# Masked eight-head cross attention with output projection, residual and layer norm

A Trainium2 kernel in raw Bass, and a series of changes to it. Each change is traced through the code, then its result is given.

The kernel folds `Wq` with `Wk` and `Wv` with `Wo` per head and runs 32 steps, four head pairs for each of eight batches. TensorE forms scores, transposes, context and output products in eight PSUM banks. Each `F32R` operand is split into a high part by ScalarE and a remainder by VectorE. VectorE also finds row maxima and does the layer norm except for `rstd`, ScalarE does the exponentials, GpSimd normalises the probabilities and forms `rstd`, and SP issues all loads and stores. The engines run step t and the tail of step t - 1 interleaved, and counting semaphores that are never reset order every hand-over.

## The reference

~~~python
import numpy as np
import jax
import jax.numpy as jnp
def _softmax(x, axis=-1):
    return jax.nn.softmax(x, axis=axis)
def _gelu(x):
    return jax.nn.gelu(x, approximate=True)
def _silu(x):
    return jax.nn.silu(x)
def _sigmoid(x):
    return jax.nn.sigmoid(x)
def _layernorm(x, axis=-1, eps=1e-05):
    m = jnp.mean(x, axis=axis, keepdims=True)
    v = jnp.var(x, axis=axis, keepdims=True)
    return (x - m) / jnp.sqrt(v + eps)
def _scatter_add(tgt, idx, src, axis=0):
    return tgt.at[idx].add(src)
def _segment_sum(src, seg, n):
    return jax.ops.segment_sum(src, seg, n)
kernel_name = 'mk_xattn_seq_d1_seqx_r4_bcb896'
def setup_inputs(seed: int=0):
    np.random.seed(seed)
    _w = jnp.asarray
    def _rec_inputs():
        import jax
        import jax.numpy as jnp
        _rk = jax.random.key(seed)
        x = -0.0009896 + 1 * jax.random.normal(jax.random.fold_in(_rk, 1), (8, 256, 256), jnp.float32)
        _lenS = 256 - jax.random.randint(jax.random.fold_in(_rk, 7), (8,), 0, max(1, 256 // 4) + 1, jnp.int32)
        _lenS2 = 256 - jax.random.randint(jax.random.fold_in(_rk, 8), (8,), 0, max(1, 256 // 4) + 1, jnp.int32)
        _ctx_768P = jax.random.normal(jax.random.fold_in(_rk, 11), (8, 16, 192), jnp.float32)
        _ctx_768c = jax.random.dirichlet(jax.random.fold_in(_rk, 511), 0.3 * jnp.ones((16,), jnp.float32), (8, 256))
        _ctx_768t = jnp.einsum('bsk,bkd->bsd', _ctx_768c, _ctx_768P)
        _ctx_768t = _ctx_768t * jax.lax.rsqrt(jnp.mean(jnp.square(_ctx_768t)) + 1e-12) * 0.953939
        ctx_768 = 0.00095986 + 0.999812 * (_ctx_768t + 0.3 * jax.random.normal(jax.random.fold_in(_rk, 611), (8, 256, 192), jnp.float32))
        _validS = jnp.arange(256)[None, :] < _lenS[:, None]
        _validS2 = jnp.arange(256)[None, :] < _lenS2[:, None]
        _causal = jnp.tril(jnp.ones((256, 256), dtype=bool))
        mask_BxS2_if1 = jnp.where(jnp.ones((8, 256), dtype=bool), 1, 0).astype(jnp.int32)
        return (x, ctx_768, mask_BxS2_if1)
    x, ctx_768, mask_BxS2_if1 = _rec_inputs()
    def _L0_xattn_setup():
        import jax, jax.numpy as jnp
        import numpy as np
        import math
        H = 8
        D = 256
        D_I = 256
        D_L = 192
        EPS = 1e-05
        key = jax.random.key(seed)
        ks = jax.random.split(key, 8)
        B, NQ, NK = (8, 196, 128)
        img_embed = jax.random.normal(ks[0], (B, NQ, D_I), dtype=jnp.float32)
        sent_embed = jax.random.normal(ks[1], (B, NK, D_L), dtype=jnp.float32)
        atten_mask = jnp.ones((B, NK), dtype=jnp.int32)
        Wq = jax.random.normal(ks[2], (D_I, H * D), dtype=jnp.float32) * (1.0 / math.sqrt(D_I))
        Wk = jax.random.normal(ks[3], (D_L, H * D), dtype=jnp.float32) * (1.0 / math.sqrt(D_L))
        Wv = jax.random.normal(ks[4], (D_L, H * D), dtype=jnp.float32) * (1.0 / math.sqrt(D_L))
        Wo = jax.random.normal(ks[5], (H * D, D_I), dtype=jnp.float32) * (1.0 / math.sqrt(H * D))
        gamma = jnp.ones((D_I,), dtype=jnp.float32)
        beta = jnp.zeros((D_I,), dtype=jnp.float32)
        return {'img_embed': img_embed, 'sent_embed': sent_embed, 'atten_mask': atten_mask, 'Wq': Wq, 'Wk': Wk, 'Wv': Wv, 'Wo': Wo, 'gamma': gamma, 'beta': beta}
    _L0_xattn_all = _L0_xattn_setup()
    _L0_xattn_in = {k: v for k, v in _L0_xattn_all.items() if k in ('Wq', 'Wk', 'Wv', 'Wo', 'gamma', 'beta')}
    del _L0_xattn_all
    return {'x': x, 'ctx_768': ctx_768, 'mask_BxS2_if1': mask_BxS2_if1, 'L0_xattn_Wq': _L0_xattn_in['Wq'], 'L0_xattn_Wk': _L0_xattn_in['Wk'], 'L0_xattn_Wv': _L0_xattn_in['Wv'], 'L0_xattn_Wo': _L0_xattn_in['Wo'], 'L0_xattn_gamma': _L0_xattn_in['gamma'], 'L0_xattn_beta': _L0_xattn_in['beta']}
def reference(x, ctx_768, mask_BxS2_if1, L0_xattn_Wq, L0_xattn_Wk, L0_xattn_Wv, L0_xattn_Wo, L0_xattn_gamma, L0_xattn_beta):
    import jax
    import jax.numpy as jnp
    def _L0_xattn_ref(img_embed, sent_embed, atten_mask, Wq, Wk, Wv, Wo, gamma, beta):
        import jax, jax.numpy as jnp
        import numpy as np
        import math
        H = 8
        D = 256
        D_I = 256
        D_L = 192
        EPS = 1e-05
        B = img_embed.shape[0]
        Q = (img_embed @ Wq).reshape(B, -1, H, D).transpose(0, 2, 1, 3)
        K = (sent_embed @ Wk).reshape(B, -1, H, D).transpose(0, 2, 1, 3)
        V = (sent_embed @ Wv).reshape(B, -1, H, D).transpose(0, 2, 1, 3)
        score = jnp.einsum('bhqd,bhkd->bhqk', Q, K) / math.sqrt(D)
        mask = (atten_mask != 0)[:, None, None, :]
        score = jnp.where(mask, score, -jnp.inf)
        attn = jax.nn.softmax(score, axis=-1)
        ctx = jnp.einsum('bhqk,bhkd->bqhd', attn, V).reshape(B, -1, H * D)
        out = ctx @ Wo + img_embed
        mu = jnp.mean(out, axis=-1, keepdims=True)
        var = jnp.var(out, axis=-1, keepdims=True)
        return (out - mu) * jax.lax.rsqrt(var + EPS) * gamma + beta
    x = _L0_xattn_ref(x, ctx_768, mask_BxS2_if1, L0_xattn_Wq, L0_xattn_Wk, L0_xattn_Wv, L0_xattn_Wo, L0_xattn_gamma, L0_xattn_beta)
    return x
_drawn_inputs = setup_inputs
def setup_inputs(seed=0):
    import zlib
    import numpy as np
    out = dict(_drawn_inputs(seed))
    spreads = {'L0_xattn_gamma': (1.0, 0.2), 'L0_xattn_beta': (0.0, 0.1)}
    factors = {}
    for name, (base, spread) in spreads.items():
        noise = np.random.default_rng([zlib.crc32(name.encode()), seed]).standard_normal(out[name].shape)
        drawn = base * np.exp(spread * noise) if base else spread * noise
        out[name] = jnp.asarray(drawn.astype(out[name].dtype))
    for name, factor in factors.items():
        out[name] = (out[name] * factor).astype(out[name].dtype)
    return out
~~~

## The kernel

This version passes the check below.

~~~python
from contextlib import ExitStack
import numpy as np
import concourse.bass as bass
from concourse import mybir
F32 = mybir.dt.float32
F32R = mybir.dt.float32r
I32 = mybir.dt.int32
ALU = mybir.AluOpType
ACT = mybir.ActivationFunctionType
P = 128
B = 8
S = 256
KV = 256
H = 8
D = 256
DI = 256
DL = 192
EPS = 1e-5
SCALE = 1.0 / D ** 0.5
UP = DL - P
PAIRS = H // 2
STEPS = B * PAIRS
QT = S // P
KT = KV // P
IT = DI // P
DT = D // P
PW = 2 * P + 2 * UP
MASKED = -3.0e38
def attention_kernel(nc, xT, x, ctxT, ctx, mask, wqT, wkT, wvT, wo, gamma, beta, out):
    es = ExitStack()
    with es:
        def sb(name, shape, dt=F32):
            return es.enter_context(nc.sbuf_tensor(name, shape, dt))
        def bank(name, shape):
            return es.enter_context(nc.psum_tensor(name, shape, F32))
        def sem(name):
            return es.enter_context(nc.semaphore(name))
        wq_raw = sb("wq_raw", [P, H * DT, DI])
        wk_raw = sb("wk_raw", [P, H * DT, DL])
        wv_raw = sb("wv_raw", [P, H * DT, DL])
        wo_raw = sb("wo_raw", [P, H * DT, DI])
        A_hi = sb("A_hi", [P, IT, PAIRS * PW], F32R)
        A_lo = sb("A_lo", [P, IT, PAIRS * PW], F32R)
        CL_hi = sb("CL_hi", [P, H, DI], F32R)
        CL_lo = sb("CL_lo", [P, H, DI], F32R)
        CU_hi = sb("CU_hi", [P, PAIRS, DI], F32R)
        CU_lo = sb("CU_lo", [P, PAIRS, DI], F32R)
        gamma_sb = sb("gamma_sb", [P, DI])
        beta_sb = sb("beta_sb", [P, DI])
        ident = sb("ident", [P, P])
        eps_col = sb("eps_col", [P, QT])
        power_col = sb("power_col", [P, QT])
        xT_raw = sb("xT_raw", [P, IT, S])
        xT_hi = sb("xT_hi", [P, IT, S], F32R)
        xT_lo = sb("xT_lo", [P, IT, S], F32R)
        ctxT_raw = sb("ctxT_raw", [P, 2, KV])
        ctxT_hi = sb("ctxT_hi", [P, 2, KV], F32R)
        ctxT_lo = sb("ctxT_lo", [P, 2, KV], F32R)
        ctx_raw = sb("ctx_raw", [P, KT, DL])
        ctxL_hi = sb("ctxL_hi", [P, KT, P], F32R)
        ctxL_lo = sb("ctxL_lo", [P, KT, P], F32R)
        ctxU_hi = sb("ctxU_hi", [P, KT, 3 * UP], F32R)
        ctxU_lo = sb("ctxU_lo", [P, KT, 3 * UP], F32R)
        mask_raw = sb("mask_raw", [P, KV], I32)
        mask_low = sb("mask_low", [P, KV])
        mask_bias = sb("mask_bias", [P, KV])
        x_res = sb("x_res", [P, QT, DI])
        gL_hi = sb("gL_hi", [P, 2, S], F32R)
        gL_lo = sb("gL_lo", [P, 2, S], F32R)
        gU = sb("gU", [P, 2, S], F32R)
        neg_scores = sb("neg_scores", [P, 2 * QT, KV])
        neg_max = sb("neg_max", [P, 2 * QT])
        probs = sb("probs", [P, 2 * QT, KV])
        row_sum = sb("row_sum", [P, 2 * QT])
        inv_sum = sb("inv_sum", [P, 2 * QT])
        pT_hi = sb("pT_hi", [P, KT, 2, S], F32R)
        pT_lo = sb("pT_lo", [P, KT, 2, S], F32R)
        tL_hi = sb("tL_hi", [P, 2, S], F32R)
        tL_lo = sb("tL_lo", [P, 2, S], F32R)
        tU_hi = sb("tU_hi", [P, S], F32R)
        tU_lo = sb("tU_lo", [P, S], F32R)
        y = sb("y", [P, QT, DI])
        y_scaled = sb("y_scaled", [P, QT, DI])
        y_out = sb("y_out", [P, QT, DI])
        stats = sb("stats", [P, QT, 6])
        mean_var = sb("mean_var", [P, QT, 2])
        var_eps = sb("var_eps", [P, QT])
        rstd = sb("rstd", [P, QT])
        score_bank = [bank("score_bank0", [P, QT, KV]), bank("score_bank1", [P, QT, KV])]
        pT_bank = [bank("pT_bank0", [P, KT, S]), bank("pT_bank1", [P, KT, S])]
        tL_bank = bank("tL_bank", [P, 2, S])
        tU_bank = bank("tU_bank", [P, 2, S])
        gL_bank = bank("gL_bank", [P, 2, S])
        out_bank = bank("out_bank", [P, QT, DI])
        gU_bank = score_bank[1]
        fold_banks = [pT_bank[0], pT_bank[1], tL_bank, tU_bank]
        q_weights_in = [sem(f"q_weights_in{j}") for j in range(PAIRS)]
        o_weights_in = [sem(f"o_weights_in{j}") for j in range(PAIRS)]
        affine_in = sem("affine_in")
        xT_in = sem("xT_in")
        ctxT_in = sem("ctxT_in")
        ctx_in = sem("ctx_in")
        mask_in = sem("mask_in")
        x_res_in = sem("x_res_in")
        out_stored = sem("out_stored")
        constants = sem("constants")
        pads_zeroed = sem("pads_zeroed")
        A_product = sem("A_product")
        A_hi_done = sem("A_hi_done")
        A_split = sem("A_split")
        C_product = sem("C_product")
        C_hi_done = sem("C_hi_done")
        C_split = sem("C_split")
        xT_hi_done = sem("xT_hi_done")
        xT_split = sem("xT_split")
        ctxT_hi_done = sem("ctxT_hi_done")
        ctxT_split = sem("ctxT_split")
        ctx_hi_done = sem("ctx_hi_done")
        ctx_split = sem("ctx_split")
        mask_lowered = sem("mask_lowered")
        mask_ready = sem("mask_ready")
        g_product = sem("g_product")
        g_hi_done = sem("g_hi_done")
        g_split = sem("g_split")
        scores_done = sem("scores_done")
        max_done = sem("max_done")
        exp_done = sem("exp_done")
        inv_done = sem("inv_done")
        probs_done = sem("probs_done")
        pT_done = sem("pT_done")
        pT_hi_done = sem("pT_hi_done")
        pT_split = sem("pT_split")
        t_product = sem("t_product")
        t_hi_done = sem("t_hi_done")
        t_split = sem("t_split")
        out_product = sem("out_product")
        y_done = sem("y_done")
        stats_done = sem("stats_done")
        mean_done = sem("mean_done")
        var_eps_done = sem("var_eps_done")
        rstd_done = sem("rstd_done")
        y_scaled_done = sem("y_scaled_done")
        y_out_done = sem("y_out_done")
        waits_passed = sem("waits_passed")
        block = es.enter_context(nc.Block())
        def batch_of(src, b):
            if isinstance(b, int):
                return src[b]
            return src[bass.ds(b, 1)].rearrange("o p a c -> p (o a) c")
        @block.sync
        def _(sp):
            def load_xT(b):
                sp.dma_start(xT_raw[:], batch_of(xT, b)).then_inc(xT_in, 16)
            def load_ctxT(b):
                sp.dma_start(ctxT_raw[:], batch_of(ctxT, b)).then_inc(ctxT_in, 16)
            def load_ctx(b):
                sp.dma_start(ctx_raw[:], batch_of(ctx, b)).then_inc(ctx_in, 16)
            def load_x_res(b):
                sp.dma_start(x_res[:], batch_of(x, b)).then_inc(x_res_in, 16)
            def load_mask(b):
                src = mask[b:b + 1] if isinstance(b, int) else mask[bass.ds(b, 1)]
                sp.dma_start(mask_raw[:], src.broadcast_to((P, KV))).then_inc(mask_in, 16)
            def store_out(b):
                sp.wait_ge(y_out_done, QT * b + QT)
                sp.dma_start(batch_of(out, b), y_out[:]).then_inc(out_stored, 16)
            per = 2 * DT
            for j in range(PAIRS):
                tiles = slice(j * per, (j + 1) * per)
                sp.dma_start(wk_raw[:, tiles], wkT[:, tiles]).then_inc(q_weights_in[j], 16)
                sp.dma_start(wq_raw[:, tiles], wqT[:, tiles]).then_inc(q_weights_in[j], 16)
                if j == 0:
                    load_xT(0)
            load_ctxT(0)
            load_mask(0)
            load_ctx(0)
            for j in range(PAIRS):
                tiles = slice(j * per, (j + 1) * per)
                sp.dma_start(wv_raw[:, tiles], wvT[:, tiles]).then_inc(o_weights_in[j], 16)
                sp.dma_start(wo_raw[:, tiles], wo[:, tiles]).then_inc(o_weights_in[j], 16)
            load_x_res(0)
            sp.dma_start(gamma_sb[:], gamma.broadcast_to((P, DI))).then_inc(affine_in, 16)
            sp.dma_start(beta_sb[:], beta.broadcast_to((P, DI))).then_inc(affine_in, 16)
            with sp.Fori(0, B - 1) as b:
                sp.wait_ge(xT_split, b + 1)
                load_xT(b + 1)
                sp.wait_ge(ctxT_split, b + 1)
                load_ctxT(b + 1)
                sp.wait_ge(mask_lowered, b + 1)
                load_mask(b + 1)
                sp.wait_ge(ctx_split, 2 * b + 2)
                load_ctx(b + 1)
                sp.wait_ge(y_done, b + 1)
                load_x_res(b + 1)
                store_out(b)
            store_out(B - 1)
            sp.wait_ge(out_stored, 16 * B)
        @block.tensor
        def _(pe):
            def split_products(into, pairs, first=True, last=True, shared=False):
                for n, (stationary, moving) in enumerate(pairs):
                    ins = nc.tensor.matmul(into, stationary, moving, start=first and n == 0,
                                           stop=last and n == len(pairs) - 1, skip_group_check=shared)
                return ins
            def fold_A(h):
                if h % 2 == 0:
                    pe.wait_ge(q_weights_in[h // 2], 32)
                if h >= len(fold_banks):
                    pe.wait_ge(A_split, 2 * (h - len(fold_banks)) + 2)
                dst = fold_banks[h % len(fold_banks)][:].rearrange("p a c -> p (a c)")
                for i in range(IT):
                    for d in range(DT):
                        ins = nc.tensor.matmul(dst[:, i * DL:(i + 1) * DL],
                                               wq_raw[:, h * DT + d, i * P:(i + 1) * P],
                                               wk_raw[:, h * DT + d, :], start=d == 0, stop=d == DT - 1)
                ins.then_inc(A_product, 1)
            def fold_C(j):
                pe.wait_ge(o_weights_in[j], 32)
                if j == 0:
                    pe.wait_ge(A_split, 2 * H)
                if j >= 2:
                    pe.wait_ge(C_split, 2 * (j - 2) + 2)
                lower, upper = fold_banks[2 * (j % 2)], fold_banks[2 * (j % 2) + 1]
                for hh in range(2):
                    h = 2 * j + hh
                    for d in range(DT):
                        ins = nc.tensor.matmul(lower[:, hh, :], wv_raw[:, h * DT + d, 0:P],
                                               wo_raw[:, h * DT + d, :], start=d == 0, stop=d == DT - 1)
                ins.then_inc(C_product, 1)
                for hh in range(2):
                    h = 2 * j + hh
                    for d in range(DT):
                        ins = nc.tensor.matmul(upper[hh * UP:(hh + 1) * UP, 0, :],
                                               wv_raw[:, h * DT + d, P:DL],
                                               wo_raw[:, h * DT + d, :], start=d == 0, stop=d == DT - 1)
                ins.then_inc(C_product, 1)
            def query_products(t, j, b):
                if j == 0:
                    pe.wait_ge(xT_split, b + 1)
                col = j * PW
                def tile(into, at):
                    pairs = []
                    for i in range(IT):
                        hi, lo = A_hi[:, i, at:at + P], A_lo[:, i, at:at + P]
                        pairs += [(hi, xT_hi[:, i, :]), (hi, xT_lo[:, i, :]), (lo, xT_hi[:, i, :])]
                    return split_products(into, pairs)
                tile(gL_bank[:, 0, :], col)
                tile(gL_bank[:, 1, :], col + P).then_inc(g_product, 1)
                if not (isinstance(t, int) and t == 0):
                    pe.wait_ge(max_done, 4 * t)
                tile(gU_bank[:, 0, :], col + 2 * P).then_inc(g_product, 1)
            def scores(t, j, b):
                if j == 0:
                    pe.wait_ge(ctxT_split, b + 1)
                for hh in range(2):
                    pe.wait_ge(g_split, 3 * t + 2 + hh)
                    for q in range(QT):
                        rows = slice(q * P, (q + 1) * P)
                        hi, lo, up = gL_hi[:, hh, rows], gL_lo[:, hh, rows], gU[:, hh, rows]
                        ins = split_products(score_bank[hh][:, q, :],
                                             [(hi, ctxT_hi[:, 0, :]), (hi, ctxT_lo[:, 0, :]), (lo, ctxT_hi[:, 0, :]),
                                              (up, ctxT_hi[:, 1, :]), (up, ctxT_lo[:, 1, :])])
                    ins.then_inc(scores_done, 1)
            def transposes(t):
                for hh in range(2):
                    pe.wait_ge(probs_done, 2 * t + 1 + hh)
                    for k in range(KT):
                        for q in range(QT):
                            ins = nc.tensor.transpose(pT_bank[hh][:, k, q * P:(q + 1) * P],
                                                      probs[:, hh * QT + q, k * P:(k + 1) * P], ident[:])
                    ins.then_inc(pT_done, 1)
            def context_products(t, j, b):
                if j == 0:
                    pe.wait_ge(ctx_split, 2 * b + 2)
                pe.wait_ge(pT_split, 2 * t + 2)
                pairs = []
                for k in range(KT):
                    hi, lo = ctxL_hi[:, k, :], ctxL_lo[:, k, :]
                    pairs += [(hi, pT_hi[:, k]), (hi, pT_lo[:, k]), (lo, pT_hi[:, k])]
                split_products(tL_bank[:], pairs).then_inc(t_product, 1)
                pairs = []
                for hh in range(2):
                    cols = slice(UP, 3 * UP) if hh == 0 else slice(0, 2 * UP)
                    for k in range(KT):
                        hi, lo = ctxU_hi[:, k, cols], ctxU_lo[:, k, cols]
                        pairs += [(hi, pT_hi[:, k, hh]), (hi, pT_lo[:, k, hh]), (lo, pT_hi[:, k, hh])]
                split_products(tU_bank[:, 0, :], pairs).then_inc(t_product, 1)
            def output_products(t, j, b):
                if j == 0 and not (isinstance(b, int) and b == 0):
                    pe.wait_ge(y_done, b)
                pe.wait_ge(t_split, 2 * t + 2)
                for q in range(QT):
                    rows = slice(q * P, (q + 1) * P)
                    pairs = []
                    for hh in range(2):
                        hi, lo, h = tL_hi[:, hh, rows], tL_lo[:, hh, rows], 2 * j + hh
                        pairs += [(hi, CL_hi[:, h]), (hi, CL_lo[:, h]), (lo, CL_hi[:, h])]
                    hi, lo = tU_hi[:, rows], tU_lo[:, rows]
                    pairs += [(hi, CU_hi[:, j]), (hi, CU_lo[:, j]), (lo, CU_hi[:, j])]
                    ins = split_products(out_bank[:, q, :], pairs, first=j == 0 and q == 0,
                                         last=j == PAIRS - 1, shared=True)
                ins.then_inc(out_product, 1)
            def step(t, j, b, before=True, after=True):
                jb, bb = (j - 1) % PAIRS, b - 1 if j == 0 else b
                ja, ba = (j + 1) % PAIRS, b + 1 if j == PAIRS - 1 else b
                if before:
                    transposes(t - 1)
                scores(t, j, b)
                if before:
                    context_products(t - 1, jb, bb)
                if after:
                    query_products(t + 1, ja, ba)
                if before:
                    output_products(t - 1, jb, bb)
            for h in range(H):
                fold_A(h)
            pe.wait_ge(A_split, 2 * H)
            query_products(0, 0, 0)
            step(0, 0, 0, before=False)
            for j in range(PAIRS):
                fold_C(j)
            pe.wait_ge(constants, 3)
            pe.wait_ge(C_split, 2 * PAIRS)
            with pe.Fori(0, B - 1) as b:
                for j in range(1, PAIRS):
                    step(PAIRS * b + j, j, b)
                step(PAIRS * b + PAIRS, 0, b + 1)
            for j in range(1, PAIRS):
                step(STEPS - PAIRS + j, j, B - 1, after=j < PAIRS - 1)
            transposes(STEPS - 1)
            context_products(STEPS - 1, PAIRS - 1, B - 1)
            output_products(STEPS - 1, PAIRS - 1, B - 1)
        @block.scalar
        def _(act):
            def hi_part(dst, src):
                return nc.scalar.activation(dst, src, ACT.Copy)
            def A_hi_part(h):
                act.wait_ge(A_product, h + 1)
                src = fold_banks[h % len(fold_banks)][:].rearrange("p a c -> p (a c)")[:, 0:IT * DL] \
                    .rearrange("p (i f) -> p i f", i=IT)
                low = (h // 2) * PW + (h % 2) * P
                up = (h // 2) * PW + 2 * P + (h % 2) * UP
                hi_part(A_hi[:, :, low:low + P], src[:, :, 0:P]).then_inc(A_hi_done, 1)
                hi_part(A_hi[:, :, up:up + UP], src[:, :, P:DL]).then_inc(A_hi_done, 1)
            def C_hi_part(j):
                lower, upper = fold_banks[2 * (j % 2)], fold_banks[2 * (j % 2) + 1]
                act.wait_ge(C_product, 2 * j + 1)
                hi_part(CL_hi[:, 2 * j:2 * j + 2, :], lower[:]).then_inc(C_hi_done, 1)
                act.wait_ge(C_product, 2 * j + 2)
                hi_part(CU_hi[:, j, :], upper[:, 0, :]).then_inc(C_hi_done, 1)
            def xT_hi_part(b):
                act.wait_ge(xT_in, 16 * b + 16)
                hi_part(xT_hi[:], xT_raw[:]).then_inc(xT_hi_done, 1)
            def ctxT_hi_part(b):
                act.wait_ge(ctxT_in, 16 * b + 16)
                hi_part(ctxT_hi[:], ctxT_raw[:]).then_inc(ctxT_hi_done, 1)
            def ctx_hi_part(b):
                act.wait_ge(ctx_in, 16 * b + 16)
                hi_part(ctxL_hi[:], ctx_raw[:, :, 0:P]).then_inc(ctx_hi_done, 1)
                hi_part(ctxU_hi[:, :, UP:2 * UP], ctx_raw[:, :, P:DL]).then_inc(ctx_hi_done, 1)
            def g_hi_part(t):
                act.wait_ge(g_product, 2 * t + 1)
                hi_part(gL_hi[:], gL_bank[:]).then_inc(g_hi_done, 1)
                act.wait_ge(g_product, 2 * t + 2)
                hi_part(gU[0:UP, 0, :], gU_bank[0:UP, 0, :]).then_inc(g_hi_done, 1)
                hi_part(gU[UP:P, 1, :], gU_bank[UP:P, 0, :]).then_inc(g_hi_done, 1)
            def exponentials(t):
                for n in range(2 * QT):
                    act.wait_ge(max_done, 4 * t + 1 + n)
                    nc.scalar.activation(probs[:, n, :], neg_scores[:, n, :], ACT.Exp,
                                         bias=neg_max[:, n:n + 1], scale=-1.0,
                                         accum_out=row_sum[:, n:n + 1]).then_inc(exp_done, 1)
            def pT_hi_part(t):
                for hh in range(2):
                    act.wait_ge(pT_done, 2 * t + 1 + hh)
                    hi_part(pT_hi[:, :, hh, :], pT_bank[hh][:]).then_inc(pT_hi_done, 1)
            def t_hi_part(t):
                act.wait_ge(t_product, 2 * t + 1)
                hi_part(tL_hi[:], tL_bank[:]).then_inc(t_hi_done, 1)
                act.wait_ge(t_product, 2 * t + 2)
                hi_part(tU_hi[:], tU_bank[:, 0, :]).then_inc(t_hi_done, 1)
            def step(t, j, b, before=True, after=True):
                if before:
                    pT_hi_part(t - 1)
                if j == PAIRS - 1 and after:
                    xT_hi_part(b + 1)
                exponentials(t)
                if before:
                    t_hi_part(t - 1)
                if j == PAIRS - 1 and after:
                    ctxT_hi_part(b + 1)
                if j == 0 and before:
                    ctx_hi_part(b)
                if after:
                    g_hi_part(t + 1)
            for h in range(H):
                A_hi_part(h)
            xT_hi_part(0)
            g_hi_part(0)
            ctxT_hi_part(0)
            step(0, 0, 0, before=False)
            ctx_hi_part(0)
            for j in range(PAIRS):
                C_hi_part(j)
            with act.Fori(0, B - 1) as b:
                for j in range(1, PAIRS):
                    step(PAIRS * b + j, j, b)
                step(PAIRS * b + PAIRS, 0, b + 1)
            for j in range(1, PAIRS):
                step(STEPS - PAIRS + j, j, B - 1, after=j < PAIRS - 1)
            pT_hi_part(STEPS - 1)
            t_hi_part(STEPS - 1)
        @block.vector
        def _(dve):
            def waited():
                dve.sem_inc(waits_passed, 1)
            def lo_part(dst, whole, hi):
                return nc.vector.tensor_tensor(dst, whole, hi.bitcast(F32), ALU.subtract)
            def A_lo_part(h):
                src = fold_banks[h % len(fold_banks)][:].rearrange("p a c -> p (a c)")[:, 0:IT * DL] \
                    .rearrange("p (i f) -> p i f", i=IT)
                low = (h // 2) * PW + (h % 2) * P
                up = (h // 2) * PW + 2 * P + (h % 2) * UP
                dve.wait_ge(A_hi_done, 2 * h + 2)
                lo_part(A_lo[:, :, low:low + P], src[:, :, 0:P], A_hi[:, :, low:low + P]).then_inc(A_split, 1)
                lo_part(A_lo[:, :, up:up + UP], src[:, :, P:DL], A_hi[:, :, up:up + UP]).then_inc(A_split, 1)
            def C_lo_part(j):
                lower, upper = fold_banks[2 * (j % 2)], fold_banks[2 * (j % 2) + 1]
                dve.wait_ge(C_hi_done, 2 * j + 1)
                lo_part(CL_lo[:, 2 * j:2 * j + 2, :], lower[:], CL_hi[:, 2 * j:2 * j + 2, :]).then_inc(C_split, 1)
                dve.wait_ge(C_hi_done, 2 * j + 2)
                lo_part(CU_lo[:, j, :], upper[:, 0, :], CU_hi[:, j, :]).then_inc(C_split, 1)
            def xT_lo_part(b):
                dve.wait_ge(xT_hi_done, b + 1)
                lo_part(xT_lo[:], xT_raw[:], xT_hi[:]).then_inc(xT_split, 1)
            def ctxT_lo_part(b):
                dve.wait_ge(ctxT_hi_done, b + 1)
                lo_part(ctxT_lo[:], ctxT_raw[:], ctxT_hi[:]).then_inc(ctxT_split, 1)
            def ctx_lo_part(b):
                dve.wait_ge(ctx_hi_done, 2 * b + 2)
                lo_part(ctxL_lo[:], ctx_raw[:, :, 0:P], ctxL_hi[:]).then_inc(ctx_split, 1)
                lo_part(ctxU_lo[:, :, UP:2 * UP], ctx_raw[:, :, P:DL],
                        ctxU_hi[:, :, UP:2 * UP]).then_inc(ctx_split, 1)
            def mask_part(b):
                dve.wait_ge(mask_in, 16 * b + 16)
                nc.vector.tensor_scalar(mask_low[:], mask_raw[:], 0, MASKED, ALU.is_equal,
                                        ALU.mult).then_inc(mask_lowered, 1)
                dve.wait_ge(mask_lowered, b + 1)
                nc.vector.tensor_scalar(mask_bias[:], mask_low[:], 4.0, None, ALU.mult).then_inc(mask_ready, 1)
            def g_lo_part(t):
                dve.wait_ge(g_hi_done, 3 * t + 1)
                lo_part(gL_lo[:], gL_bank[:], gL_hi[:]).then_inc(g_split, 1)
                dve.wait_ge(g_hi_done, 3 * t + 3)
                lo_part(gU[UP:P, 0, :], gU_bank[0:UP, 0, :], gU[0:UP, 0, :]).then_inc(g_split, 1)
                lo_part(gU[0:UP, 1, :], gU_bank[UP:P, 0, :], gU[UP:P, 1, :]).then_inc(g_split, 1)
            def maxima(t, b):
                for hh in range(2):
                    dve.wait_ge(mask_ready, b + 1)
                    dve.wait_ge(scores_done, 2 * t + 1 + hh)
                    waited()
                    for q in range(QT):
                        n = hh * QT + q
                        nc.vector.tensor_tensor_reduce(
                            out=neg_scores[:, n, :], in0=score_bank[hh][:, q, :], in1=mask_bias[:],
                            scale=-SCALE, scalar=3.0e38, op0=ALU.add, op1=ALU.min,
                            accum_out=neg_max[:, n:n + 1]).then_inc(max_done, 1)
            def inverse_sum(t, hh):
                dve.wait_ge(exp_done, 4 * t + QT * (hh + 1))
                nc.vector.reciprocal(inv_sum[:, QT * hh:QT * hh + QT],
                                     row_sum[:, QT * hh:QT * hh + QT]).then_inc(inv_done, 1)
            def pT_lo_part(t):
                for hh in range(2):
                    dve.wait_ge(pT_hi_done, 2 * t + 1 + hh)
                    lo_part(pT_lo[:, :, hh, :], pT_bank[hh][:], pT_hi[:, :, hh, :]).then_inc(pT_split, 1)
            def t_lo_part_lower(t):
                dve.wait_ge(t_hi_done, 2 * t + 1)
                lo_part(tL_lo[:], tL_bank[:], tL_hi[:]).then_inc(t_split, 1)
            def t_lo_part_upper(t):
                dve.wait_ge(t_hi_done, 2 * t + 2)
                lo_part(tU_lo[:], tU_bank[:, 0, :], tU_hi[:]).then_inc(t_split, 1)
            def residual_and_statistics(b):
                dve.wait_ge(x_res_in, 16 * b + 16)
                dve.wait_ge(out_product, PAIRS * b + PAIRS)
                nc.vector.tensor_tensor(y[:], out_bank[:], x_res[:], ALU.add).then_inc(y_done, 1)
                dve.wait_ge(y_done, b + 1)
                for q in range(QT):
                    nc.vector.bn_stats(stats[:, q, :], y[:, q, :]).then_inc(stats_done, 1)
                for q in range(QT):
                    dve.wait_ge(stats_done, QT * b + q + 1)
                    waited()
                    nc.vector.bn_aggr(mean_var[:, q, :], stats[:, q, :]).then_inc(mean_done, 1)
            def normalise(b):
                for q in range(QT):
                    if q == 0:
                        dve.wait_ge(mean_done, QT * b + QT)
                        dve.wait_ge(rstd_done, b + 1)
                    nc.vector.scalar_tensor_tensor(
                        y_scaled[:, q, :], y[:, q, :], mean_var[:, q, 0:1], gamma_sb[:],
                        ALU.subtract, ALU.mult).then_inc(y_scaled_done, 1)
                dve.wait_ge(out_stored, 16 * b)
                for q in range(QT):
                    dve.wait_ge(y_scaled_done, QT * b + q + 1)
                    nc.vector.scalar_tensor_tensor(
                        y_out[:, q, :], y_scaled[:, q, :], rstd[:, q:q + 1], beta_sb[:],
                        ALU.mult, ALU.add).then_inc(y_out_done, 1)
            def step(t, j, b, before=True, after=True, ends=None):
                if before:
                    pT_lo_part(t - 1)
                if j == PAIRS - 1 and after:
                    xT_lo_part(b + 1)
                maxima(t, b)
                inverse_sum(t, 0)
                if before:
                    t_lo_part_lower(t - 1)
                inverse_sum(t, 1)
                if before:
                    t_lo_part_upper(t - 1)
                if j == PAIRS - 1 and after:
                    ctxT_lo_part(b + 1)
                    mask_part(b + 1)
                if j == 0 and before:
                    ctx_lo_part(b)
                if after:
                    g_lo_part(t + 1)
                if ends is not None:
                    normalise(ends)
                if j == 0 and before:
                    residual_and_statistics(b - 1)
            for part in (ctxU_hi, ctxU_lo):
                nc.vector.memset(part[:].bitcast(F32), 0.0).then_inc(pads_zeroed, 1)
            for h in range(H):
                A_lo_part(h)
            xT_lo_part(0)
            g_lo_part(0)
            ctxT_lo_part(0)
            mask_part(0)
            step(0, 0, 0, before=False)
            ctx_lo_part(0)
            for j in range(PAIRS):
                C_lo_part(j)
            dve.wait_ge(affine_in, 32)
            step(1, 1, 0)
            with dve.Fori(0, B - 1) as b:
                step(PAIRS * b + 2, 2, b)
                step(PAIRS * b + 3, 3, b)
                step(PAIRS * b + 4, 0, b + 1)
                step(PAIRS * b + 5, 1, b + 1, ends=b)
            step(STEPS - 2, 2, B - 1)
            step(STEPS - 1, 3, B - 1, after=False)
            pT_lo_part(STEPS - 1)
            t_lo_part_lower(STEPS - 1)
            t_lo_part_upper(STEPS - 1)
            residual_and_statistics(B - 1)
            normalise(B - 1)
        @block.gpsimd
        def _(pool):
            nc.gpsimd.memset(ident[:], 0.0).then_inc(constants, 1)
            nc.gpsimd.memset(eps_col[:], EPS)
            nc.gpsimd.memset(power_col[:], -0.5).then_inc(constants, 1)
            pool.wait_ge(constants, 2)
            nc.gpsimd.affine_select(out=ident[:], in_=ident[:], compare_op=ALU.not_equal, fill=1.0, base=0,
                                    pattern=[[-1, P]], channel_multiplier=1).then_inc(constants, 1)
            def normalise_probs(t):
                for hh in range(2):
                    rows = slice(QT * hh, QT * hh + QT)
                    inv = inv_sum[:, rows].rearrange("p (n o) -> p n o", o=1).broadcast_to((P, QT, KV))
                    pool.wait_ge(inv_done, 2 * t + 1 + hh)
                    nc.gpsimd.tensor_tensor(probs[:, rows, :], probs[:, rows, :], inv, ALU.mult) \
                        .then_inc(probs_done, 1)
            def deviation(b):
                pool.wait_ge(mean_done, QT * b + QT)
                nc.gpsimd.tensor_tensor(var_eps[:], mean_var[:, :, 1], eps_col[:], ALU.add).then_inc(var_eps_done, 1)
                pool.wait_ge(var_eps_done, b + 1)
                nc.gpsimd.tensor_tensor(rstd[:], var_eps[:], power_col[:], ALU.pow).then_inc(rstd_done, 1)
            for j in range(PAIRS + 1):
                normalise_probs(j)
            with pool.Fori(1, B - 1) as b:
                deviation(b - 1)
                for j in range(1, PAIRS + 1):
                    normalise_probs(PAIRS * b + j)
            deviation(B - 2)
            for j in range(1, PAIRS):
                normalise_probs(STEPS - PAIRS + j)
            deviation(B - 1)
def kernel(x, ctx_768, mask_BxS2_if1, L0_xattn_Wq, L0_xattn_Wk, L0_xattn_Wv, L0_xattn_Wo, L0_xattn_gamma,
           L0_xattn_beta):
    import concourse.bacc as bacc
    from concourse.bass_utils import run_bass_kernel_spmd
    def tiles(a):
        *lead, rows, cols = a.shape
        return np.ascontiguousarray(np.moveaxis(a.reshape(*lead, rows // P, P, cols), -3, -2))
    x, ctx, mask = np.asarray(x), np.asarray(ctx_768), np.asarray(mask_BxS2_if1)
    wq, wk, wv, wo = (np.asarray(w) for w in (L0_xattn_Wq, L0_xattn_Wk, L0_xattn_Wv, L0_xattn_Wo))
    ctxT = ctx.transpose(0, 2, 1)
    arrays = {
        "xT": tiles(x.transpose(0, 2, 1)),
        "x": tiles(x),
        "ctxT": tiles(np.concatenate([ctxT, ctxT[:, P:]], axis=1)),
        "ctx": tiles(ctx),
        "mask": np.ascontiguousarray(mask),
        "wqT": tiles(wq.T),
        "wkT": tiles(wk.T),
        "wvT": tiles(wv.T),
        "wo": tiles(wo),
        "gamma": np.asarray(L0_xattn_gamma).reshape(1, DI),
        "beta": np.asarray(L0_xattn_beta).reshape(1, DI),
    }
    nc = bacc.Bacc("TRN2", target_bir_lowering=False, num_devices=1)
    inputs = {f"in_{name}": a for name, a in arrays.items()}
    args = [nc.dram_tensor(name, a.shape, mybir.dt.from_np(a.dtype), kind="ExternalInput").ap()
            for name, a in inputs.items()]
    out = nc.dram_tensor("out", (B, P, QT, DI), F32, kind="ExternalOutput").ap()
    attention_kernel(nc, *args, out)
    result = run_bass_kernel_spmd(nc, [inputs], core_ids=[0])
    rows = result.results[0]["out"]
    return np.ascontiguousarray(rows.transpose(0, 2, 1, 3)).reshape(B, S, DI)
~~~

## The check

Each version is built for the chip and then run in the instruction-level simulator with its race detector on. The run must end, and the outputs must be finite and agree with the reference within bounds. A version can fail by a data race (a PSUM bank conflict among them), a semaphore race, a deadlock, NaN or inf, wrong values, a read of memory that it has not written, or a refusal by the build. The simulator fills memory that was never written with NaN and refuses most reads of bytes that still belong to an earlier tile.

## Change 1, to the kernel above

~~~diff
--- before.py
+++ after.py
@@ -134,7 +134,7 @@
         t_hi_done = sem("t_hi_done")
         t_split = sem("t_split")
         out_product = sem("out_product")
-        y_done = sem("y_done")
+        out_bank_read = sem("out_bank_read")
         stats_done = sem("stats_done")
         mean_done = sem("mean_done")
         var_eps_done = sem("var_eps_done")
@@ -163,6 +163,7 @@
             def store_out(b):
                 sp.wait_ge(y_out_done, QT * b + QT)
                 sp.dma_start(batch_of(out, b), y_out[:]).then_inc(out_stored, 16)
+            sp.sem_inc(out_stored, 16)
             per = 2 * DT
             for j in range(PAIRS):
                 tiles = slice(j * per, (j + 1) * per)
@@ -189,7 +190,7 @@
                 load_mask(b + 1)
                 sp.wait_ge(ctx_split, 2 * b + 2)
                 load_ctx(b + 1)
-                sp.wait_ge(y_done, b + 1)
+                sp.wait_ge(out_bank_read, b + 2)
                 load_x_res(b + 1)
                 store_out(b)
             store_out(B - 1)
@@ -285,8 +286,8 @@
                         pairs += [(hi, pT_hi[:, k, hh]), (hi, pT_lo[:, k, hh]), (lo, pT_hi[:, k, hh])]
                 split_products(tU_bank[:, 0, :], pairs).then_inc(t_product, 1)
             def output_products(t, j, b):
-                if j == 0 and not (isinstance(b, int) and b == 0):
-                    pe.wait_ge(y_done, b)
+                if j == 0:
+                    pe.wait_ge(out_bank_read, b + 1)
                 pe.wait_ge(t_split, 2 * t + 2)
                 for q in range(QT):
                     rows = slice(q * P, (q + 1) * P)
@@ -480,8 +481,8 @@
             def residual_and_statistics(b):
                 dve.wait_ge(x_res_in, 16 * b + 16)
                 dve.wait_ge(out_product, PAIRS * b + PAIRS)
-                nc.vector.tensor_tensor(y[:], out_bank[:], x_res[:], ALU.add).then_inc(y_done, 1)
-                dve.wait_ge(y_done, b + 1)
+                nc.vector.tensor_tensor(y[:], out_bank[:], x_res[:], ALU.add).then_inc(out_bank_read, 1)
+                dve.wait_ge(out_bank_read, b + 2)
                 for q in range(QT):
                     nc.vector.bn_stats(stats[:, q, :], y[:, q, :]).then_inc(stats_done, 1)
                 for q in range(QT):
@@ -496,7 +497,7 @@
                     nc.vector.scalar_tensor_tensor(
                         y_scaled[:, q, :], y[:, q, :], mean_var[:, q, 0:1], gamma_sb[:],
                         ALU.subtract, ALU.mult).then_inc(y_scaled_done, 1)
-                dve.wait_ge(out_stored, 16 * b)
+                dve.wait_ge(out_stored, 16 * b + 16)
                 for q in range(QT):
                     dve.wait_ge(y_scaled_done, QT * b + q + 1)
                     nc.vector.scalar_tensor_tensor(
@@ -525,6 +526,7 @@
                     normalise(ends)
                 if j == 0 and before:
                     residual_and_statistics(b - 1)
+            dve.sem_inc(out_bank_read, 1)
             for part in (ctxU_hi, ctxU_lo):
                 nc.vector.memset(part[:].bitcast(F32), 0.0).then_inc(pads_zeroed, 1)
             for h in range(H):
~~~

This change renames `y_done` to `out_bank_read`, gives it and `out_stored` a starting credit, and shifts the waits on them in the loop, `output_products`, `residual_and_statistics` and `normalise`. Two things are to be checked: whether each raised `out_bank_read` wait still stands for the same finished read of `out_bank`, and whether the closing `sp.wait_ge(out_stored, 16 * B)` passes only after all `B` stores have landed.

`dve.sem_inc(out_bank_read, 1)` gives a credit of 1, and the `tensor_tensor` that reads `out_bank[:]` and `x_res[:]` adds 1 per batch. After the read for batch b the count is b + 2, so `sp.wait_ge(out_bank_read, b + 2)` and `dve.wait_ge(out_bank_read, b + 2)` both follow that read. `output_products` at `j == 0` waits for b + 1, the credit plus the reads of the b earlier batches. Each raised wait stands for the same finished read.

`out_stored` receives 16 from `sp.sem_inc(out_stored, 16)` and 8 * 16 = 128 from the eight stores, 144 in all. `normalise(B - 1)` waits for 16 * 7 + 16 = 128, the credit plus seven stores, before it writes `y_out`. `store_out(B - 1)` is issued only after `y_out_done` reaches 16, which that same `normalise` supplies.

The count is therefore already 128 when SP issues the eighth store. The closing `sp.wait_ge(out_stored, 16 * B)` asks for 128 and passes at once. No later line waits on `out_stored`, so the program ends with the increments from 128 to 144, and the landing of batch 7, ordered before nothing.

Verdict: it fails with a semaphore race.

Result: the version failed with a semaphore race.

~~~text
SemaphoreRace: The program ends on core 0 but no engine of the core is ordered after these semaphore increments. Wait for each on core 0 before the program ends (a plain Pool drain also waits for Pool's own DMAs):
  semaphore $114 out_stored: SP (I-120) (incremented it to 144)
~~~

## Change 2, to the kernel above

This one passes the check and is taken as given; a later change starts from it.

~~~diff
--- before.py
+++ after.py
@@ -486,7 +486,6 @@
                     nc.vector.bn_stats(stats[:, q, :], y[:, q, :]).then_inc(stats_done, 1)
                 for q in range(QT):
                     dve.wait_ge(stats_done, QT * b + q + 1)
-                    waited()
                     nc.vector.bn_aggr(mean_var[:, q, :], stats[:, q, :]).then_inc(mean_done, 1)
             def normalise(b):
                 for q in range(QT):
~~~

## Change 3, on top of change 2

~~~diff
--- before.py
+++ after.py
@@ -411,8 +411,6 @@
             t_hi_part(STEPS - 1)
         @block.vector
         def _(dve):
-            def waited():
-                dve.sem_inc(waits_passed, 1)
             def lo_part(dst, whole, hi):
                 return nc.vector.tensor_tensor(dst, whole, hi.bitcast(F32), ALU.subtract)
             def A_lo_part(h):
@@ -452,11 +450,10 @@
                 dve.wait_ge(g_hi_done, 3 * t + 3)
                 lo_part(gU[UP:P, 0, :], gU_bank[0:UP, 0, :], gU[0:UP, 0, :]).then_inc(g_split, 1)
                 lo_part(gU[0:UP, 1, :], gU_bank[UP:P, 0, :], gU[UP:P, 1, :]).then_inc(g_split, 1)
-            def maxima(t, b):
-                for hh in range(2):
-                    dve.wait_ge(mask_ready, b + 1)
+            def maxima(t):
+                for hh in range(2):
+                    dve.wait_ge(mask_ready, 1)
                     dve.wait_ge(scores_done, 2 * t + 1 + hh)
-                    waited()
                     for q in range(QT):
                         n = hh * QT + q
                         nc.vector.tensor_tensor_reduce(
@@ -485,6 +482,7 @@
                 for q in range(QT):
                     nc.vector.bn_stats(stats[:, q, :], y[:, q, :]).then_inc(stats_done, 1)
                 for q in range(QT):
+                    dve.wait_ge(affine_in, 32)
                     dve.wait_ge(stats_done, QT * b + q + 1)
                     nc.vector.bn_aggr(mean_var[:, q, :], stats[:, q, :]).then_inc(mean_done, 1)
             def normalise(b):
@@ -495,7 +493,8 @@
                     nc.vector.scalar_tensor_tensor(
                         y_scaled[:, q, :], y[:, q, :], mean_var[:, q, 0:1], gamma_sb[:],
                         ALU.subtract, ALU.mult).then_inc(y_scaled_done, 1)
-                dve.wait_ge(out_stored, 16 * b)
+                if not (isinstance(b, int) and b == 0):
+                    dve.wait_ge(out_stored, 16 * b)
                 for q in range(QT):
                     dve.wait_ge(y_scaled_done, QT * b + q + 1)
                     nc.vector.scalar_tensor_tensor(
@@ -506,7 +505,7 @@
                     pT_lo_part(t - 1)
                 if j == PAIRS - 1 and after:
                     xT_lo_part(b + 1)
-                maxima(t, b)
+                maxima(t)
                 inverse_sum(t, 0)
                 if before:
                     t_lo_part_lower(t - 1)
~~~

This change removes `waited()`, makes `maxima` wait for `mask_ready` at 1 in every batch, adds an `affine_in` wait before `bn_aggr`, and skips the `out_stored` wait for a literal batch 0. Two things are to be checked: whether every later batch's `mask_bias` write is ordered before the `maxima` that reads it, and whether `normalise` overwrites `y_out` only after the previous store has landed.

`mask_part` writes `mask_bias` and raises `mask_ready` once per batch. Batch 0's write makes it 1, which `dve.wait_ge(mask_ready, 1)` awaits. For batch b + 1 the write is issued in step 4b + 3, ahead of `g_lo_part(t + 1)`, and the first reader is `maxima` in step 4b + 4. Both are Vector instructions, with three subtractions of `g_lo_part` and two of `pT_lo_part` between them. The Trainium skill, "VectorE: DVE Perf Modes", reports the stale same-engine read for consecutive operations and says one intervening operation removes it. Also, `scores` waits for `g_split` from that `g_lo_part`, and `maxima` waits for `scores_done`. Every later write is ordered before its reader.

`normalise` is called with the variable of `dve.Fori(0, B - 1)` and with `B - 1`, which is 7. No call passes a literal 0, so the `out_stored` wait is always kept. Store b needs `y_out_done` at 2b + 2, which `normalise(b)` itself supplies, so only b stores exist at its wait and 16b is their full sum.

`affine_in` reached 32 before `step(1, 1, 0)`, and nothing waits on `waits_passed`.

Verdict: it passes the check.

Result: the version passed the check.

## Change 4, to the kernel above

~~~diff
--- before.py
+++ after.py
@@ -134,7 +134,7 @@
         t_hi_done = sem("t_hi_done")
         t_split = sem("t_split")
         out_product = sem("out_product")
-        y_done = sem("y_done")
+        out_bank_read = sem("out_bank_read")
         stats_done = sem("stats_done")
         mean_done = sem("mean_done")
         var_eps_done = sem("var_eps_done")
@@ -163,6 +163,7 @@
             def store_out(b):
                 sp.wait_ge(y_out_done, QT * b + QT)
                 sp.dma_start(batch_of(out, b), y_out[:]).then_inc(out_stored, 16)
+            sp.sem_inc(out_stored, 16)
             per = 2 * DT
             for j in range(PAIRS):
                 tiles = slice(j * per, (j + 1) * per)
@@ -189,11 +190,11 @@
                 load_mask(b + 1)
                 sp.wait_ge(ctx_split, 2 * b + 2)
                 load_ctx(b + 1)
-                sp.wait_ge(y_done, b + 1)
+                sp.wait_ge(out_bank_read, b + 2)
                 load_x_res(b + 1)
                 store_out(b)
             store_out(B - 1)
-            sp.wait_ge(out_stored, 16 * B)
+            sp.wait_ge(out_stored, 16 * B + 16)
         @block.tensor
         def _(pe):
             def split_products(into, pairs, first=True, last=True, shared=False):
@@ -285,8 +286,8 @@
                         pairs += [(hi, pT_hi[:, k, hh]), (hi, pT_lo[:, k, hh]), (lo, pT_hi[:, k, hh])]
                 split_products(tU_bank[:, 0, :], pairs).then_inc(t_product, 1)
             def output_products(t, j, b):
-                if j == 0 and not (isinstance(b, int) and b == 0):
-                    pe.wait_ge(y_done, b)
+                if j == 0:
+                    pe.wait_ge(out_bank_read, b + 1)
                 pe.wait_ge(t_split, 2 * t + 2)
                 for q in range(QT):
                     rows = slice(q * P, (q + 1) * P)
@@ -480,8 +481,8 @@
             def residual_and_statistics(b):
                 dve.wait_ge(x_res_in, 16 * b + 16)
                 dve.wait_ge(out_product, PAIRS * b + PAIRS)
-                nc.vector.tensor_tensor(y[:], out_bank[:], x_res[:], ALU.add).then_inc(y_done, 1)
-                dve.wait_ge(y_done, b + 1)
+                nc.vector.tensor_tensor(y[:], out_bank[:], x_res[:], ALU.add).then_inc(out_bank_read, 1)
+                dve.wait_ge(out_bank_read, b + 2)
                 for q in range(QT):
                     nc.vector.bn_stats(stats[:, q, :], y[:, q, :]).then_inc(stats_done, 1)
                 for q in range(QT):
@@ -496,7 +497,7 @@
                     nc.vector.scalar_tensor_tensor(
                         y_scaled[:, q, :], y[:, q, :], mean_var[:, q, 0:1], gamma_sb[:],
                         ALU.subtract, ALU.mult).then_inc(y_scaled_done, 1)
-                dve.wait_ge(out_stored, 16 * b)
+                dve.wait_ge(out_stored, 16 * b + 16)
                 for q in range(QT):
                     dve.wait_ge(y_scaled_done, QT * b + q + 1)
                     nc.vector.scalar_tensor_tensor(
@@ -525,6 +526,7 @@
                     normalise(ends)
                 if j == 0 and before:
                     residual_and_statistics(b - 1)
+            dve.sem_inc(out_bank_read, 1)
             for part in (ctxU_hi, ctxU_lo):
                 nc.vector.memset(part[:].bitcast(F32), 0.0).then_inc(pads_zeroed, 1)
             for h in range(H):
~~~

This change renames `y_done` to `out_bank_read`, gives it and `out_stored` a starting credit, and raises the waits on both, the closing one included. Two things are to be checked: whether `out_stored` may take a `sem_inc` of 16 beside its DMA increments and still show each store landed, and whether every `out_bank_read` wait, with the credit counted, follows the intended read of `out_bank` and `x_res`.

`out_stored` gets 16 from `sp.sem_inc(out_stored, 16)` and 16 from each store. The Trainium skill, "DMA: Bandwidth & Descriptors", says only a DMA's full 16 shows that all its data landed; its table also asks that a DMA semaphore be 0 at first use. This version departs from that second rule, since the semaphore holds 16 at its first store. The offset is constant and both waits carry it, so no wait can take the credit for a store. `normalise(b)` waits for `16 * b + 16`. Store b needs `y_out_done` at 2b + 2 from that same call, so at its wait only the credit and b stores can have counted, and the threshold is their full sum. The closing wait is 16 * 8 + 16 = 144, the sum of the credit and all eight stores.

`dve.sem_inc(out_bank_read, 1)` is Vector's first instruction and waits for nothing. Each `tensor_tensor` over `out_bank[:]` and `x_res[:]` adds 1, so the read for batch b makes the count b + 2. SP waits for b + 2 before `load_x_res(b + 1)` overwrites `x_res`. Vector waits for b + 2 before `bn_stats` reads `y`. TensorE waits for b + 1, the credit and b earlier reads, before its first output matmul of batch b restarts `out_bank`; for batch 0 the credit alone suffices.

Verdict: it passes the check.

Result: the version passed the check.

## Change 5, on top of change 3

~~~diff
--- before.py
+++ after.py
@@ -452,8 +452,8 @@
                 lo_part(gU[0:UP, 1, :], gU_bank[UP:P, 0, :], gU[UP:P, 1, :]).then_inc(g_split, 1)
             def maxima(t):
                 for hh in range(2):
+                    dve.wait_ge(scores_done, 2 * t + 1 + hh)
                     dve.wait_ge(mask_ready, 1)
-                    dve.wait_ge(scores_done, 2 * t + 1 + hh)
                     for q in range(QT):
                         n = hh * QT + q
                         nc.vector.tensor_tensor_reduce(
@@ -482,7 +482,6 @@
                 for q in range(QT):
                     nc.vector.bn_stats(stats[:, q, :], y[:, q, :]).then_inc(stats_done, 1)
                 for q in range(QT):
-                    dve.wait_ge(affine_in, 32)
                     dve.wait_ge(stats_done, QT * b + q + 1)
                     nc.vector.bn_aggr(mean_var[:, q, :], stats[:, q, :]).then_inc(mean_done, 1)
             def normalise(b):
@@ -536,17 +535,13 @@
             for j in range(PAIRS):
                 C_lo_part(j)
             dve.wait_ge(affine_in, 32)
-            step(1, 1, 0)
-            with dve.Fori(0, B - 1) as b:
+            for j in range(1, PAIRS):
+                step(j, j, 0)
+            with dve.Fori(1, B) as b:
+                step(PAIRS * b, 0, b)
+                step(PAIRS * b + 1, 1, b, ends=b - 1)
                 step(PAIRS * b + 2, 2, b)
                 step(PAIRS * b + 3, 3, b)
-                step(PAIRS * b + 4, 0, b + 1)
-                step(PAIRS * b + 5, 1, b + 1, ends=b)
-            step(STEPS - 2, 2, B - 1)
-            step(STEPS - 1, 3, B - 1, after=False)
-            pT_lo_part(STEPS - 1)
-            t_lo_part_lower(STEPS - 1)
-            t_lo_part_upper(STEPS - 1)
             residual_and_statistics(B - 1)
             normalise(B - 1)
         @block.gpsimd
~~~

This change swaps the waits in `maxima`, drops an `affine_in` wait, and rewrites the vector engine's main loop to run over whole batches without the separate closing steps. Two things are to be checked: whether every count awaited by `step(PAIRS * b + 3, 3, b)` at `b = B - 1` is produced, and whether `pT_split` and `t_split` reach the counts that step `STEPS - 1` needs.

`step(PAIRS * b + 3, 3, b)` leaves `after` at True. On the trip b = 7 this is step 31, and `if j == PAIRS - 1 and after:` calls `xT_lo_part(8)`, which waits for `xT_hi_done` at 9. ScalarE raises `xT_hi_done` in `xT_hi_part(0)` and in seven trips of its loop, 8 in all; its last step has `after=j < PAIRS - 1`, False for j = 3. SP likewise loads `xT` only eight times. The ninth increment has no producer.

Vector stops there, ahead of `maxima` for step 31. `max_done` stands at 4 * 31 = 124, so ScalarE's `exponentials(31)` waits for 125. `inv_done` stands at 62, so GpSimd's `normalise_probs(31)` waits for 63. TensorE's `output_products` for step 30 lacks `t_split` at 62, which Vector would raise only after that `maxima`, and SP's `store_out(B - 1)` lacks `y_out_done` at 16. All wait on Vector.

Even past that wait, `pT_lo_part` and the two `t_lo_part` calls would run for steps 0 to 30 only, giving 62 on `pT_split` and `t_split`, while TensorE needs 64 of each for step 31. That is a second deadlock, but it lies behind the `xT_hi_done` wait, which Vector meets first.

Verdict: it deadlocks.

Result: the version deadlocked.

~~~text
DeadlockException: Deadlock detected!
simulate(): machine quiescent with 57 timeline(s) still parked — deadlock:
  core 0 I-117: parked on SemWait { wait: SyncWait { sync_type: semaphore, id: 152, ant_name: Some("y_out_done"), wait_mode: sem_ge_imm, wait_value: Some(16), wait_reg: None }, receive_overhead_ns: 0 }
  core 0 I-1309: parked on DeviceAcquire { device: Engine { engine: Activation, component: WAIT_STAGE }, role: OTHER, parts: DeviceParts { mask: 65535, mode: 0 } }
  core 0 I-1309: parked on SemWait { wait: SyncWait { sync_type: semaphore, id: 135, ant_name: Some("max_done"), wait_mode: sem_ge_imm, wait_value: Some(125), wait_reg: None }, receive_overhead_ns: 8 }
  core 0 I-1311: parked on DeviceAcquire { device: Engine { engine: Activation, component: WAIT_STAGE }, role: OTHER, parts: DeviceParts { mask: 65535, mode: 0 } }
[cut]
~~~

## Change 6, to the kernel above

~~~diff
--- before.py
+++ after.py
@@ -294,10 +294,13 @@
                     for hh in range(2):
                         hi, lo, h = tL_hi[:, hh, rows], tL_lo[:, hh, rows], 2 * j + hh
                         pairs += [(hi, CL_hi[:, h]), (hi, CL_lo[:, h]), (lo, CL_hi[:, h])]
+                    split_products(out_bank[:, q, :], pairs, first=j == 0 and q == 0, last=False, shared=True)
+                pe.wait_ge(t_split, 2 * t + 2)
+                for q in range(QT):
+                    rows = slice(q * P, (q + 1) * P)
                     hi, lo = tU_hi[:, rows], tU_lo[:, rows]
-                    pairs += [(hi, CU_hi[:, j]), (hi, CU_lo[:, j]), (lo, CU_hi[:, j])]
-                    ins = split_products(out_bank[:, q, :], pairs, first=j == 0 and q == 0,
-                                         last=j == PAIRS - 1, shared=True)
+                    pairs = [(hi, CU_hi[:, j]), (hi, CU_lo[:, j]), (lo, CU_hi[:, j])]
+                    ins = split_products(out_bank[:, q, :], pairs, first=False, last=j == PAIRS - 1, shared=True)
                 ins.then_inc(out_product, 1)
             def step(t, j, b, before=True, after=True):
                 jb, bb = (j - 1) % PAIRS, b - 1 if j == 0 else b
@@ -311,15 +314,19 @@
                     query_products(t + 1, ja, ba)
                 if before:
                     output_products(t - 1, jb, bb)
-            for h in range(H):
+            for h in range(H - 2):
                 fold_A(h)
-            pe.wait_ge(A_split, 2 * H)
+            pe.wait_ge(A_split, 4)
             query_products(0, 0, 0)
-            step(0, 0, 0, before=False)
-            for j in range(PAIRS):
+            for h in range(H - 2, H):
+                fold_A(h)
+            scores(0, 0, 0)
+            fold_C(0)
+            query_products(1, 1, 0)
+            for j in range(1, PAIRS):
                 fold_C(j)
             pe.wait_ge(constants, 3)
-            pe.wait_ge(C_split, 2 * PAIRS)
+            pe.wait_ge(C_split, 2 * (PAIRS - 1))
             with pe.Fori(0, B - 1) as b:
                 for j in range(1, PAIRS):
                     step(PAIRS * b + j, j, b)
~~~

This change divides `output_products` into lower and upper passes, moves the last two `fold_A` calls behind `query_products(0, 0, 0)` and `fold_C(0)` ahead of `query_products(1, 1, 0)`, and lowers two waits. Two things are to be checked: whether `xT_split` can reach 1 before `fold_A(6)` and `fold_A(7)` are issued, and whether `C_split` at `2 * (PAIRS - 1)` suffices for the later uses of `fold_banks`, `CL_lo` and `CU_lo`.

TensorE now issues `fold_A(0)` to `fold_A(5)`, passes `pe.wait_ge(A_split, 4)`, and enters `query_products(0, 0, 0)`, whose first line at `j == 0` waits for `xT_split` at 1. Only `xT_lo_part(0)` on Vector raises `xT_split` to 1, and Vector issues it after the whole loop of `A_lo_part(h)` for eight heads.

Six folds give `A_product` 6, `A_hi_done` 12 and `A_split` 12. Vector's `A_lo_part(6)` waits for `A_hi_done` at 14. ScalarE's `A_hi_part(6)` waits for `A_product` at 7, and its own `xT_hi_part(0)` also stands behind that loop. The seventh `A_product` comes from `fold_A(6)`, which TensorE issues only after `query_products(0, 0, 0)`. TensorE waits for Vector, Vector for ScalarE, and ScalarE for TensorE: the circle is closed.

The lowered `C_split` wait of 6 covers pairs 0 to 2. Pair 3 uses `tL_bank` and `tU_bank`, whose next writer, `context_products`, waits for `pT_split` from Vector work queued after `C_lo_part(3)`. Pair 3's `CL_lo` and `CU_lo` are read in `output_products(3, 3, 0)`, behind a later `t_split`. That place holds, but TensorE never gets past `query_products(0, 0, 0)`.

Verdict: it deadlocks.

Result: the version deadlocked.

~~~text
DeadlockException: Deadlock detected!
simulate(): machine quiescent with 73 timeline(s) still parked — deadlock:
  core 0 I-1032: parked on SemWait { wait: SyncWait { sync_type: semaphore, id: 117, ant_name: Some("A_product"), wait_mode: sem_ge_imm, wait_value: Some(7), wait_reg: None }, receive_overhead_ns: 8 }
  core 0 I-1033: parked on DeviceAcquire { device: Engine { engine: Activation, component: WAIT_STAGE }, role: OTHER, parts: DeviceParts { mask: 65535, mode: 0 } }
  core 0 I-1035: parked on DeviceAcquire { device: Engine { engine: Activation, component: WAIT_STAGE }, role: OTHER, parts: DeviceParts { mask: 65535, mode: 0 } }
  core 0 I-1036: parked on DeviceAcquire { device: Engine { engine: Activation, component: WAIT_STAGE }, role: OTHER, parts: DeviceParts { mask: 65535, mode: 0 } }
[cut]
~~~
